# A change to a kernel

A Trainium2 kernel in raw Bass. Each change is traced through the code before it is run; then its result is given, and at the end why.

## The inputs

The reference program's inputs, by name, type and shape:

~~~text
L0_attn_x: float32 [1, 8192, 512]
L0_attn_in_proj_w: float32 [2, 2048, 512]
L0_attn_conv_w: float32 [2, 1024, 1, 4]
L0_attn_conv_b: float32 [2, 1024]
L0_attn_x_proj_w: float32 [2, 64, 1024]
L0_attn_dt_proj_w: float32 [2, 1024, 32]
L0_attn_dt_proj_b: float32 [2, 1024]
L0_attn_A_log: float32 [2, 1024, 16]
L0_attn_D: float32 [2, 1024]
L0_attn_out_proj_w: float32 [2, 512, 1024]
L0_ffn_ln_gamma: float32 [512]
L0_ffn_ln_beta: float32 [512]
L0_ffn_mu: float32 [512, 16, 16]
L0_ffn_scale: float32 [1]
L0_ffn_w1: float32 [16, 512, 128]
L0_ffn_b1: float32 [16, 128]
L0_ffn_w2: float32 [16, 128, 512]
L0_ffn_b2: float32 [16, 512]
~~~

## The kernel

This version passes the check below. Parts that the changes do not touch are left out, as marked.

~~~python
from contextlib import ExitStack
import concourse.bass as bass
from concourse import mybir
ALU = mybir.AluOpType
ACT = mybir.ActivationFunctionType
AX_X = mybir.AxisListType.X
F32 = mybir.dt.float32
P = 128
D_MODEL = 512
D_INNER = 1024
STATES = 16
TAPS = 4
RANK = 32
SEQ = 8192
LAYERS = 2
T = 512
J = T // P
NC = SEQ // T
KD = D_MODEL // P
NB = D_INNER // P
HB = NB // 2
GROUPS = 2 * STATES
SCANS = GROUPS * HB
XD = RANK + 2 * STATES
PAR = STATES + TAPS + 3
LN_EPS = 1e-5
NORM_EPS = 1e-12
EXPERTS = 16
SLOTS = 256
HID = 128
RING = 2
# ... lines 32 to 39 stand in the diff
PRODUCTS = {"delta": 1, "conv_half": KD, "conv": TAPS, "out": NB, "x_proj": NB, "delta_next": 1, "turn_c": 1, "gate": KD, "norm": 1}
SLOTS_BODY = GROUPS * HB
# ... lines 42 to 48 stand in the diff
        ('product_next', 0), 55: ('sum_next', 1), 59: ('product_next', 1)}
HEAD_AT = {24: ('exponent', 1), 28: ('state', 1), 56: ('exponent_next', 0), 61: ('state_next', 0)}
HEAD_EXP_AT = {51: ('exp', 1), 117: ('exp_next', 0)}
BFIRST_AT = 24
NORM_SLOTS = (10, 11, 13, 14, 20, 22, 25, 27, 28, 30, 31, 51, 52, 53, 56)
NORM_STEPS = [("sum", j) for j in range(J)] + [("mean", 0)] + [("square", j) for j in range(J)] + [("log", 0), ("rstd", 0)] + [
              ("scale", j) for j in range(J)]
NORM_AT = dict(zip(NORM_SLOTS, NORM_STEPS))
BIAS_AT = 22
NORM_AHEAD = 2
NOT_FIRST = ("out",)
NOT_LAST = ("conv_half", "conv", "x_proj", "delta_next", "turn_c")
Y_AT = ((116, 118, 122, 124), (20, 28, 36, 44))
DIAG_AT = {106: (0, 0), 110: (0, 1), 119: (0, 2), 121: (0, 3), 12: (1, 0), 17: (1, 1), 26: (1, 2), 34: (1, 3)}
U_LOAD_AT = {25: [(0, 0)], 26: [(0, 1)], 30: [(0, 2)], 31: [(0, 3)], 3: [(1, 0)], 4: [(1, 1)], 7: [(1, 2)], 9: [(1, 3)]}
U_STORE_AT = {12: 0, 18: 1}
TURNS = 2
SUM_LAG = 1
H_RING = 3
B_RING = 2
DEC_RING = 4
BU_RING = 3
def turn_tiles():
    order, carried = [[] for _ in range(SLOTS_BODY)], []
    for s in range(SLOTS_BODY):
        k, j = divmod(s - SUM_LAG, J)
        order[s].append(("state", (k - 1) % GROUPS, j))
        if k < 1:
            carried.append(order[s][-1])
        for hf in range(2):
            if s in Y_AT[hf]:
                order[s].append(("y", hf, Y_AT[hf].index(s)))
                if hf == 1:
                    carried.append(order[s][-1])
    return order, carried
TURN_AT, CARRIED = turn_tiles()
WEIGHT = {"x_proj": 1.1, "delta": 1.25, "delta_next": 1.25, "turn_c": 0.5, "norm": 0.5, "state": 0.55, "y": 1.6}
def timetable():
    room = [-sum(WEIGHT[tile[0]] for tile in tiles_at) for tiles_at in TURN_AT]
    whole = sum(PRODUCTS[kind] * WEIGHT.get(kind, 1.0) for kind, _, _ in ORDER) - sum(room)
    room = [r + whole / (SLOTS_BODY - 3) for r in room]
    slot, left, end_of = 0, room[0], {}
    work, take = [[] for _ in range(SLOTS_BODY)], [[] for _ in range(2 * SLOTS_BODY)]
    for i, (kind, x, earliest) in enumerate(ORDER):
        if kind == "conv":
            earliest = max(earliest, end_of["conv_half", x] + CONV_LAG + TAKE_LATER.get(("conv_half", x), 0))
        if kind == "x_proj":
            earliest = end_of["conv", NB - 1] + TAKE_LATER.get(("conv", NB - 1), 0) + TAKE_LAG + SILU_LATER[1] + 4
        if kind in ("turn_c", "delta_next"):
            earliest = end_of["x_proj", 0] + XDBL_LAG + TAKE_LATER.get(("x_proj", 0), 0)
        slots = []
        for q in range(PRODUCTS[kind]):
            while left < WEIGHT.get(kind, 1.0) / 2 or slot < earliest:
                slot += 1
                left = min(left, 1.0) + room[slot]
            slots.append(slot)
            left -= WEIGHT.get(kind, 1.0)
        for at in sorted(set(slots)):
            lo = slots.index(at)
            work[at].append((kind, x, i, lo, lo + slots.count(at)))
        end = end_of[kind, x] = slots[-1]
        late = end + TAKE_LAG + TAKE_LATER.get((kind, x), 0)
        if kind == "conv_half":
            take[late - TAPS_LEAD].append(("taps", x, i))
        take[late].append((kind, x, i))
        if kind.startswith("delta") and x % 2 == 1:
            for q, part in enumerate(("exp", "ln")):
                take[late + 1 + q].append((part + kind[5:], x // 2, i))
        if kind == "conv" and x % HB == HB - 1:
            take[late + SILU_LATER[x // HB]].append(("silu_u", x // HB, i))
        if kind == "gate" and x % HB == HB - 1:
            take[late + SILU_LATER[2 + x // HB]].append(("silu_z", x // HB, i))
    return work, take, end_of
WORK, TAKE, END_OF = timetable()
def tiles(first, last, norms):
    kept = [i for i, (kind, _, _) in enumerate(ORDER)
            if not (first and kind in NOT_FIRST or last and kind in NOT_LAST or kind == "norm" and not norms)]
    return {i: n for n, i in enumerate(kept)}, len(kept)
PROJ_PROLOGUE = NB + 1 + 1 + HB + NORM_AHEAD * KD
V_AT = (0, 3)
HALF_Q = STATES // 2
V_BUFFER = (0, 1, 2, 1, 2, 1, 2, 1, 2, 1, 0, 1, 0, 1, 0, 1)
def by_act(tile):
    return tile[0] == "state" and tile[2] == V_AT[tile[1] % 2]
def emptied_before(q):
# ... lines 134 to 153 left out
        self.before, self.at_end = {}, [None] * TURNS
# ... lines 155 to 175 left out
class Kind:
# ... lines 177 to 186 left out
    def has(self, what):
        return not (self.first and what in NOT_FIRST or self.last and what in NOT_LAST or what == "norm" and not self.norms)
# ... lines 189 to 207 left out
def mamba_stack(nc, ctx, d, rstd, nmr):
# ... lines 209 to 230 left out
    delta = sb("delta", [P, NB, T])
# ... lines 232 to 252 left out
    proj = ps("proj", [P, RING, T])
# ... lines 254 to 274 left out
    proj_full = sem("proj_full")
    proj_done = sem("proj_done")
    convin_set = sem("convin_set")
    u_set = sem("u_set")
    xdbl_set = sem("xdbl_set")
# ... lines 280 to 324 left out
    LAST_NORM = ORDER.index(("norm", KD - 1, 0))
    @block.sync
    def _(sp):
# ... lines 328 to 383 left out
        def body(G, kind, before_last=False):
            new = kind.layer + 1
            next_but_one = kind.layer_next if not before_last else new
            for k in range(GROUPS):
# ... lines 388 to 390 left out
                if k in U_STORE_AT and kind.has("conv"):
# ... lines 392 to 448 left out
    def _(pe):
# ... lines 450 to 456 left out
        def conv_half(out, X, layer, b, part):
# ... lines 458 to 464 left out
        def conv(out, X, b, part):
# ... lines 466 to 468 left out
        def x_proj(out, X, layer, part):
# ... lines 470 to 473 left out
        def gate(out, G, layer, b, part):
# ... lines 475 to 486 left out
        def turn_c(out, X):
# ... lines 488 to 525 left out
        def turn_tile(G, kind, tile):
            what, x, j = tile
            out = turn_bank(G, kind, tile)
            if what == "state":
# ... lines 530 to 546 left out
        for b in range(NB):
            conv_half(prologue_bank(n), X, 0, b, (0, KD))
# ... lines 549 to 552 left out
        x_proj(prologue_bank(n), X, 0, (0, NB))
        n += 1
        turn_c(prologue_bank(n), X)
# ... lines 556 to 559 left out
        def body(G, kind):
            for s in range(SLOTS_BODY):
# ... lines 562 to 564 left out
                for what, x, i, lo, hi in WORK[s]:
# ... lines 566 to 568 left out
                    if what == "delta":
                        delta_proj(out, G, kind.layer, x)
                    if what == "delta_next":
                        delta_proj(out, G + 1, kind.layer_next, x)
                    if what == "conv_half":
                        conv_half(out, G + 1, kind.layer_next, x, (lo, hi))
                    if what == "conv":
                        conv(out, G + 1, x, (lo, hi))
# ... lines 577 to 579 left out
                    if what == "norm":
                        turn_rows(out, G + NORM_AHEAD, x)
                    if what == "x_proj":
                        x_proj(out, G + 1, kind.layer_next, (lo, hi))
                    if what == "turn_c":
                        turn_c(out, G + 1)
                    if what == "gate":
                        gate(out, G, kind.layer, x, (lo, hi))
# ... lines 588 to 596 left out
    def _(act):
# ... lines 598 to 633 left out
        def conv_half(src, freed, X, b):
# ... lines 635 to 641 left out
        def conv(src, X, b):
# ... lines 643 to 649 left out
        def x_proj(src, X):
# ... lines 651 to 660 left out
        def turn_c(src, X):
            act.copy(c_next[:], src.rearrange("p (j r) -> p j r", j=J)[:, :, RANK + STATES:XD]).then_inc(proj_done, 1)
        def delta_parts(src, X, b):
# ... lines 664 to 666 left out
            act.activation(delta[:, b, :], src, ACT.Relu).then_inc(proj_done, 1)
# ... lines 668 to 673 left out
        def gate(src, b):
# ... lines 675 to 684 left out
        def norm(X, what, j):
            step = X * 11
            if what == "sum":
# ... lines 688 to 720 left out
        def decay_of(G, kind, k, b):
# ... lines 722 to 726 left out
            act.activation(decay[:, (G * SLOTS_BODY + s) % DEC_RING, 1:T], delta[:, blk, 1:T], ACT.Exp,
# ... lines 728 to 738 left out
        def product(G, kind, tile):
# ... lines 740 to 764 left out
        for slot in NORM_AT:
            norm(0, *NORM_AT[slot])
# ... lines 767 to 770 left out
        for b in range(NB):
            if b > 1:
                act.wait_ge(first_conv, b - 1)
            conv_half(first_tile(n), n + C_PROJ, X, b)
            n += 1
            for what, j in late[b * 2:b * 2 + 2]:
                norm(1, what, j)
# ... lines 778 to 784 left out
        x_proj(first_tile(n), X)
        n += 1
        turn_c(first_tile(n), X)
# ... lines 788 to 798 left out
        def take_tiles(G, position, kind, now, behind):
            for what, x, i in TAKE[position]:
                if what.startswith("taps"):
                    if kind.has("conv_half"):
                        taps(kind.layer_next, x)
                    continue
                if not kind.has({"silu_u": "conv", "silu_z": "gate", "exp": "delta", "ln": "delta",
                                 "exp_next": "delta_next", "ln_next": "delta_next"}.get(what, what)):
# ... lines 807 to 813 left out
                if what == "delta":
# ... lines 815 to 819 left out
                if what == "conv_half":
                    conv_half(src, freed, G + 1, x)
                if what == "conv":
                    conv(src, G + 1, x)
# ... lines 824 to 827 left out
                if what == "norm":
                    store_turned(src, G + NORM_AHEAD, x, freed + 1)
                if what == "x_proj":
                    x_proj(src, G + 1)
                if what == "turn_c":
                    turn_c(src, G + 1)
                if what == "delta_next":
# ... lines 835 to 839 left out
                if what == "gate":
                    gate(src, x)
                if what == "silu_z":
                    silu_z(freed + 1, x)
        def body(G, kind):
            if kind.enters:
                set_a(G, kind.layer)
            if kind.leaves:
                last_half = ORDER.index(("conv_half", NB - 1, 0))
                clear_halo(kind.layer + 1, proj_base(G - 1, Kind(kind.layer)) + (last_half + 1 + C_PROJ))
            for k in range(GROUPS):
                for b in range(HB):
# ... lines 852 to 865 left out
                    for tile in V_TAKE[s]:
                        if tile in kind.turns.index:
                            product(G, kind, tile)
                    if s in DIAG_AT and (DIAG_AT[s][0] == 0 or not kind.first):
                        set_d(G, kind, *DIAG_AT[s])
                    if s == C_AT[1] and not kind.first:
                        act.wait_ge(x_done, dve_base(G, kind) + (kind.turns.by_dve["state", GROUPS - 1, 2] + 1 + C_TURN))
                        act.wait_ge(v_done, act_base(G, kind) + (kind.turns.by_act["state", GROUPS - 1, 3] + 1 + C_PROD))
                        take_c(1)
                    if s == C_AT[0] and not kind.last:
                        last = "state", STATES + HALF_C - 1, 2
                        act.wait_ge(x_done, dve_base(G, kind) + (kind.turns.by_dve[last] + 1 + C_TURN))
                        act.wait_ge(v_done, act_base(G, kind) + (kind.turns.by_act["state", last[1], 3] + 1 + C_PROD))
                        act.wait_ge(proj_done, proj_base(G, kind) + (kind.place[ORDER.index(("turn_c", 0, 0))] + 1 + C_PROJ))
                        take_c(0)
                    if kind.norms and s in NORM_AT:
                        norm(G + NORM_AHEAD, *NORM_AT[s])
# ... lines 883 to 889 left out
        for tile in CARRIED:
            if by_act(tile):
                product(G_END, Kind(LAYERS - 1, over=True), tile)
# ... lines 893 to 899 left out
    def _(pool):
# ... lines 901 to 922 left out
        def sum_delta(X, pair):
            lo = 2 * pair
            pool.wait_ge(softplus_set, X * HB + (pair + 1))
            pool.tensor_tensor(delta[:, lo:lo + 2, :], delta[:, lo:lo + 2, :], w[:, lo:lo + 2, :], ALU.add).then_inc(delta_set, 1)
        def product(X, pair):
# ... lines 928 to 930 left out
            pool.tensor_tensor(w[:, lo:lo + 2, :], delta[:, lo:lo + 2, :], u[:, lo:lo + 2, :], ALU.mult).then_inc(w_set, 2)
# ... lines 932 to 941 left out
        def first_exponent(X, hf):
# ... lines 943 to 946 left out
            pool.tensor_tensor(a_first[:], neg_a[:, :, blks], delta[:, blks, 0].unsqueeze(1).to_broadcast([P, STATES, HB]),
# ... lines 948 to 969 left out
        def add_pair(G, kind, op):
            q, done = op[1], sum_base(G, kind) + kind.sums.index(op) + C_PROD
            pool.wait_ge(vsum_set, done)
            pool.wait_ge(v_done, scaled(G, kind, ("state", 2 * q + 1, V_AT[1]), op in SUMS_CARRIED))
            total = prod[:, V_BUFFER[q - q % HALF_Q]]
            pool.tensor_tensor(total, total, prod[:, V_BUFFER[q]], ALU.add).then_inc(vsum_set, 1)
        def join(G, kind, op):
            hf, done = op[1], sum_base(G, kind) + kind.sums.index(op) + C_PROD
            pool.wait_ge(vsum_set, done)
            last = "state", hf * STATES + STATES - 1, 2
# ... lines 980 to 982 left out
        for pair in range(HB // 2):
            sum_delta(0, pair)
            product(0, pair)
        first_state(0, 0)
        def delta_w(G, what, pair):
            X = G + what.endswith("_next")
            if what.startswith("sum"):
                sum_delta(X, pair)
            else:
                product(X, pair)
        def body(G, kind):
            for p in range(PAIRS):
                what, pair = W_AT.get(p, ("", 0))
                if what and kind.has(what.replace("sum", "delta").replace("product", "delta")):
# ... lines 997 to 999 left out
                if p in HEAD_AT:
                    what, hf = HEAD_AT[p]
                    X = G + what.endswith("_next")
                    if what.startswith("exponent") and X < G_END and X % NC > 0:
                        first_exponent(X, hf)
                    if what.startswith("state") and X < G_END:
# ... lines 1006 to 1021 left out
    def _(dve):
# ... lines 1023 to 1026 left out
        def scan(G, kind, p):
# ... lines 1028 to 1031 left out
            if pr == 0:
                dve.wait_ge(hlast_set, G * GROUPS + (k - H_RING + 1 + C_HS))
                old = "state", (k - H_RING) % GROUPS, J - 1
# ... lines 1035 to 1043 left out
        def add_state(G, kind, k, j):
            tile = "state", k, j
# ... lines 1046 to 1051 left out
            first, before = False, ("state", k - 1 - by_act(("state", k - 1, j)), j)
# ... lines 1053 to 1074 left out
        def body(G, kind):
            for s in range(SLOTS_BODY):
                if s % 2 == 0:
                    scan(G, kind, s // 2)
                for tile in TURN_AT[s]:
                    what, x, at = tile
                    if tile in kind.turns.index and what == "state" and not by_act(tile):
# ... lines 1082 to 1096 left out
        for tile in CARRIED:
            if tile[0] == "state" and not by_act(tile):
# ... lines 1099 to 1796 left out
~~~

## The check

Each version is built for the chip and then run in the instruction-level simulator with its race detector on. The run must end, and the outputs must be finite and agree with the reference within bounds. A version can fail by a data race, a semaphore race, a deadlock, NaN or inf, wrong values, a read of memory that it has not written, or a refusal by the build. The simulator fills memory that was never written with NaN and refuses most reads of bytes that still belong to an earlier tile.

## Change 1, to the kernel above

~~~diff
--- before.py
+++ after.py
@@ -32,8 +32,8 @@
 ORDER = [('conv_half', 0, 0), ('conv_half', 1, 0), ('delta', 4, 0), ('conv', 0, 8), ('conv_half', 2, 0), ('delta',
          5, 0), ('conv', 1, 0), ('conv_half', 3, 0), ('delta', 6, 0), ('conv', 2, 0), ('delta', 7, 0), ('conv_half',
          4, 0), ('conv', 3, 0), ('conv_half', 5, 0), ('conv', 4, 0), ('conv_half', 6, 0), ('conv', 5, 0),
-         ('conv_half', 7, 0), ('conv', 6, 0), ('conv', 7, 0), ('norm', 0, 0), ('out', 0, 0), ('norm', 1, 8), ('norm', 2, 0),
-         ('x_proj', 0, 0), ('norm', 3, 0), ('turn_c', 0, 0), ('out', 1, 0), ('delta_next', 0, 0),
+         ('conv_half', 7, 0), ('conv', 6, 0), ('conv', 7, 0), ('norm', 0, 0), ('out', 0, 0), ('norm', 1, 8),
+         ('out', 1, 0), ('x_proj', 0, 0), ('norm', 2, 0), ('norm', 3, 0), ('turn_c', 0, 0), ('delta_next', 0, 0),
          ('delta_next', 1, 0), ('out', 2, 0), ('delta_next', 2, 0), ('delta_next', 3, 4), ('out', 3, 0), ('gate', 0,
          4), ('gate', 1, 0), ('gate', 2, 0), ('gate', 3, 0), ('gate', 4, 0), ('gate', 5, 0), ('gate', 6, 0),
          ('gate', 7, 0)]
@@ -42,7 +42,7 @@
 PAIRS = SLOTS_BODY // 2
 TAKE_LAG, TAPS_LEAD, XDBL_LAG, CONV_LAG, PROD_LAG = 3, 2, 3, 3, 2
 TAKE_LATER = {('out', 0): -1, ('gate', 0): 1, ('gate', 2): 2, ('delta_next', 0): -1, ('conv', 5): -1, ('delta', 5): -1}
-SILU_LATER = (4, 4, 1, 1)
+SILU_LATER = (6, 6, 4, 4)
 V_SUM_AT = (10, 10, 10, 10, 10, 10, 10, 9, 9, 9, 10, 10, 10, 10, 10, 9)
 JOIN_AT = (41, 72)
 W_AT = {13: ('sum', 2), 16: ('product', 2), 20: ('sum', 3), 23: ('product', 3), 47: ('sum_next', 0), 51:
~~~

### Trace

1. The diff has two hunks.
- `ORDER`: `('out', 1)` moves before `x_proj`, and `('norm', 2)` moves behind `x_proj`. `('turn_c', 0, 0)` is now directly followed by `('delta_next', 0, 0)`. This touches the two banks of `proj` (`RING = 2`), `proj_full`, `proj_done` and `kind.place`.
- `SILU_LATER` goes from (4, 4, 1, 1) to (6, 6, 4, 4). It moves the silu takes on ACT and the earliest slot of `x_proj`.

2. Room per slot. `SLOTS_BODY` is 32 * 4 = 128. Turned tiles weigh 128 * 0.55 + 8 * 1.6 = 83.2. Projections weigh 32 + 5 + 32 + 2 + 32 + 8.8 + 0.5 + 5 + 32 = 149.3. So `whole` = 232.5, and 232.5 / 125 = 1.86. Each slot has 1.31, and a y slot (20, 28, 36, 44, 116, 118, 122, 124) has 1.6 less.

3. First trips. `conv_half` 0 ends in slot 2. `delta` 4 ends in slot 6 with left = -0.08. `conv` 0 waits for slot 8, and the cap `min(left, 1.0)` loses 0.23. Later `conv` tiles meet their lag freely: `conv_half` 7 ends in 51, so `conv` 7 may start at 54 and starts at 55. It ends in slot 57 (68.5 + 0.23 + 6.4 = 75.13, over 1.31 gives 57.35).

4. Middle trips under the new order. `norm` 0 is in 57, `out` 0 ends in 63, `norm` 1 is in 64, and `out` 1 ends in 70. `x_proj` has earliest 57 + 3 + 6 + 4 = 70. Its first product needs 0.55 left and falls in slot 71. Before its last product, slot 76 leaves 0.54, below 0.55, so it ends in 77. `norm` 2 is in 77, and `norm` 3 is in 77 or 78, since 0.25 against 0.25 is a rounding tie.

5. `turn_c` has earliest 77 + 3 = 80. Either side of the tie gives 2.31 left in slot 80, because the cap applies at entry to it. `turn_c` takes 0.5 and leaves 1.81. `delta_next` 0 also has earliest 80 and needs only 0.625, so it falls in slot 80 too.

6. Are the takes still in ring order? The line is `late = end + TAKE_LAG + TAKE_LATER.get((kind, x), 0)`. For `turn_c` it gives 80 + 3 = 83. `TAKE_LATER` has `('delta_next', 0): -1`, so that tile gets 82. ACT therefore takes tile n + 1 one position before tile n. In the old order `out` 1, with eight products, stood between them and kept the takes apart.

7. Do other early takes already invert? `delta` 5 ends in 13, one slot after `conv_half` 2 in 12, and both takes are in 15, appended in `ORDER` order. `out` 0 ends six slots after `norm` 0. `conv` 5 has four products behind `conv_half` 6. None inverts, so the new pair is the only one among these.

8. Consequence. `proj_done` counts takes: `turn_c` ends with `.then_inc(proj_done, 1)`, and `delta_parts` ends its Relu with the same increment. Positions come from `kind.place`, as in `proj_base(G, kind) + (kind.place[...] + 1 + C_PROJ)`. The PE reuse wait is in left-out lines; its count scheme is indicated by these printed totals. With two banks, tile n + 2 (`delta_next` 1) reuses the bank of `turn_c`, and one more count after `norm` 3 stands for "tile n is emptied". That count now comes from `delta_next` 0 in take 82, while `act.copy(c_next[:], src...)` is issued at 83. PE may write `delta_next` 1 into the bank ACT still has to read. The Trainium skill's page on PSUM says a TensorE write and a ScalarE access to the same bank and quadrant at once are a collision.

9. Could this hang instead? PE writes both tiles in slot 80. The second needs only the take of `norm` 3, which comes at 80 or 81 on ACT. ACT at 82 finds `delta_next` 0 already produced. No cycle is visible. `C_AT[0]` waits on the place of `turn_c`, but its slot is in left-out lines; the premature count would only loosen that wait.

10. Silu shifts. `silu_u` for the second half moves to 57 + 3 + 6 = 66, and `x_proj` starts in 71, so ACT issues it first; the wait on `u_set` is left out. `silu_z` goes three slots further behind its gate's take, and `take` has 2 * 128 entries for carried positions. The index range closes; its consumers' waits are not printed.

11. The inversion at 82 and 83 follows from the printed timetable in every body that has both tiles. It misattributes a `proj_done` count and leaves the PE write of `delta_next` 1 unordered with ACT's read of `turn_c`. Wrong values could follow, but the race detector should meet the unordered bank access first. The forecast is a data race.

Verdict before the run: it fails with a data race (chance of passing: 6 in 100).

### Result

The version failed with a data race.

~~~text
PsumBankConflict: PSUM bank conflict (core 0): PE WRITE(proj) and the earlier Activation READ(proj) both use PSUM bank 7, partitions 0-31, and nothing orders them: the earlier instruction is Activation instruction #366 and engine PE is only synchronized with Activation instructions through #365.
Prior Instruction I-35274 : ACT TensorCopy wait:S[proj_full]>=48 out=[dt.float32@c_next_set:[[64, 128], [1, 64]]] in=[dt.float32@proj_set+560:[[1024, 128], [128, 4], [1, 16]]]  update:S[proj_done]++1
Current Instruction I-4098 :  PE Matmult wait:S[xdbl_set]>=2 out=[dt.float32@proj_set+512:[[1024, 128], [1, 512]]] in=[dt.float32@xdbl_set:[[512, 65], [1, 512]], dt.float32@w_dt_set+128:[[1024, 65], [1, 128]]] start_tensor_calc=True stop_tensor_calc=True tile_size=(128, 128) tile_position=(0, 0)  update:S[proj_full]++1
~~~

## Trying a fix

Steps 6 and 8 found this: the `Activation READ(proj)` into `c_next_set` is #366, PE is synchronized only through #365, and PE's write at `proj_set+512` uses `w_dt_set+128`, column block 1, so it is `delta_next` 1. The takes must regain ring order; removing `('delta_next', 0): -1` puts both in 83, in `ORDER` order.

~~~diff
--- before.py
+++ after.py
@@ -42,5 +42,5 @@
 PAIRS = SLOTS_BODY // 2
 TAKE_LAG, TAPS_LEAD, XDBL_LAG, CONV_LAG, PROD_LAG = 3, 2, 3, 3, 2
-TAKE_LATER = {('out', 0): -1, ('gate', 0): 1, ('gate', 2): 2, ('delta_next', 0): -1, ('conv', 5): -1, ('delta', 5): -1}
+TAKE_LATER = {('out', 0): -1, ('gate', 0): 1, ('gate', 2): 2, ('conv', 5): -1, ('delta', 5): -1}
 SILU_LATER = (6, 6, 4, 4)
 V_SUM_AT = (10, 10, 10, 10, 10, 10, 10, 9, 9, 9, 10, 10, 10, 10, 10, 9)
~~~

Position 83 now lists `turn_c` before `delta_next` 0, and `delta_next` 1 follows in 84, so each `proj_done` count again stands for its own tile. No product slot moves, because `TAKE_LATER` of `delta_next` enters no `earliest`. PE waits for takes one or two slots ahead, which the lag allows elsewhere: `norm` 3 already waits for `x_proj`. The remaining risk is a fault of the later silu takes, whose waits are left out. Chance of passing: 85 in 100.

The patched version passed the check.

The pass bears the cause out, since only the take of `delta_next` 0 moved, from 82 to 83. The later silu takes raised no fault under this check; no chip ran the patched version. The patch cures the fault. It gives up the take of `delta_next` 0 one position early and keeps the whole change. An offset of -1 for `turn_c` would also restore the order, by the same formula. What the forecast says of PE's waits rests on left-out lines.

## Why change 1 failed

The rule is the code's: takes counted by `proj_done` must follow `ORDER`, since `kind.place` numbers them so. In the base kernel `('out', 1, 0)` stood between the two tiles and kept their takes apart.

A chip would be exposed too (not run). By the collision rule of step 8 the accesses may collide, and an early write would replace `turn_c`'s data.

The trace in hindsight. The forecast was right. Step 6 decided it, with takes 83 and 82, and step 8 named the exact pair. Steps 4 and 5, which put both tiles in slot 80, hold on a recount.

Step 8 rested on the left-out PE reuse wait, and the message bears its reading out. Step 9 left the slot of `C_AT[0]` open, and step 10 left the silu waits open.

To carry over. After a change that moves tiles in `ORDER` or alters an offset in `TAKE_LATER`, compute the take positions of neighbouring tiles with their offsets. With one counting semaphore over a ring, a later tile taken first can free the earlier tile's bank too soon.
